# A hand-synchronised recommender tower: field gathers, 780 bilinear pair interactions in split bf16, and the three-layer MLP over four batch chunks

A Trainium2 kernel in raw Bass, reviewed for correctness before it was run.

## The reference

~~~python
import numpy as np
import jax
import jax.numpy as jnp
def _softmax(x, axis=-1):
    return jax.nn.softmax(x, axis=axis)
def _gelu(x):
    return jax.nn.gelu(x, approximate=True)
def _silu(x):
    return jax.nn.silu(x)
def _sigmoid(x):
    return jax.nn.sigmoid(x)
def _layernorm(x, axis=-1, eps=1e-05):
    m = jnp.mean(x, axis=axis, keepdims=True)
    v = jnp.var(x, axis=axis, keepdims=True)
    return (x - m) / jnp.sqrt(v + eps)
def _scatter_add(tgt, idx, src, axis=0):
    return tgt.at[idx].add(src)
def _segment_sum(src, seg, n):
    return jax.ops.segment_sum(src, seg, n)
kernel_name = 'mk_dlrm_tower_d1_rec_r8_9814b5'
def setup_inputs(seed: int=0):
    np.random.seed(seed)
    _w = jnp.asarray
    def _rec_inputs():
        import jax
        import jax.numpy as jnp
        _tk = jax.random.key(seed)
        dense_ctx = jax.random.normal(jax.random.fold_in(_tk, 190), (2048, 16), jnp.float32)
        ids = jnp.stack([jax.random.randint(jax.random.fold_in(_tk, 200 + f), (2048,), 0, v, jnp.int32) for f, v in enumerate([12500, 1250, 1000, 12500, 125000, 125000, 1000, 125000, 1250, 1000, 12500, 1250, 125000, 12500, 1250, 1000, 12500, 12500, 125000, 12500, 125000, 1000, 1000, 1000, 12500, 12500, 12500, 1250, 1000, 1000, 1000, 12500, 1000, 1250, 12500, 1000, 1000, 1250, 1000, 12500])], axis=1)
        tbl_0 = 0.05 * jax.random.normal(jax.random.fold_in(_tk, 500 + 0), (12500, 32), jnp.float32)
        tbl_1 = 0.05 * jax.random.normal(jax.random.fold_in(_tk, 500 + 1), (1250, 32), jnp.float32)
        tbl_2 = 0.05 * jax.random.normal(jax.random.fold_in(_tk, 500 + 2), (1000, 32), jnp.float32)
        tbl_3 = 0.05 * jax.random.normal(jax.random.fold_in(_tk, 500 + 3), (12500, 32), jnp.float32)
        tbl_4 = 0.05 * jax.random.normal(jax.random.fold_in(_tk, 500 + 4), (125000, 32), jnp.float32)
        tbl_5 = 0.05 * jax.random.normal(jax.random.fold_in(_tk, 500 + 5), (125000, 32), jnp.float32)
        tbl_6 = 0.05 * jax.random.normal(jax.random.fold_in(_tk, 500 + 6), (1000, 32), jnp.float32)
        tbl_7 = 0.05 * jax.random.normal(jax.random.fold_in(_tk, 500 + 7), (125000, 32), jnp.float32)
        tbl_8 = 0.05 * jax.random.normal(jax.random.fold_in(_tk, 500 + 8), (1250, 32), jnp.float32)
        tbl_9 = 0.05 * jax.random.normal(jax.random.fold_in(_tk, 500 + 9), (1000, 32), jnp.float32)
        tbl_10 = 0.05 * jax.random.normal(jax.random.fold_in(_tk, 500 + 10), (12500, 32), jnp.float32)
        tbl_11 = 0.05 * jax.random.normal(jax.random.fold_in(_tk, 500 + 11), (1250, 32), jnp.float32)
        tbl_12 = 0.05 * jax.random.normal(jax.random.fold_in(_tk, 500 + 12), (125000, 32), jnp.float32)
        tbl_13 = 0.05 * jax.random.normal(jax.random.fold_in(_tk, 500 + 13), (12500, 32), jnp.float32)
        tbl_14 = 0.05 * jax.random.normal(jax.random.fold_in(_tk, 500 + 14), (1250, 32), jnp.float32)
        tbl_15 = 0.05 * jax.random.normal(jax.random.fold_in(_tk, 500 + 15), (1000, 32), jnp.float32)
        tbl_16 = 0.05 * jax.random.normal(jax.random.fold_in(_tk, 500 + 16), (12500, 32), jnp.float32)
        tbl_17 = 0.05 * jax.random.normal(jax.random.fold_in(_tk, 500 + 17), (12500, 32), jnp.float32)
        tbl_18 = 0.05 * jax.random.normal(jax.random.fold_in(_tk, 500 + 18), (125000, 32), jnp.float32)
        tbl_19 = 0.05 * jax.random.normal(jax.random.fold_in(_tk, 500 + 19), (12500, 32), jnp.float32)
        tbl_20 = 0.05 * jax.random.normal(jax.random.fold_in(_tk, 500 + 20), (125000, 32), jnp.float32)
        tbl_21 = 0.05 * jax.random.normal(jax.random.fold_in(_tk, 500 + 21), (1000, 32), jnp.float32)
        tbl_22 = 0.05 * jax.random.normal(jax.random.fold_in(_tk, 500 + 22), (1000, 32), jnp.float32)
        tbl_23 = 0.05 * jax.random.normal(jax.random.fold_in(_tk, 500 + 23), (1000, 32), jnp.float32)
        tbl_24 = 0.05 * jax.random.normal(jax.random.fold_in(_tk, 500 + 24), (12500, 32), jnp.float32)
        tbl_25 = 0.05 * jax.random.normal(jax.random.fold_in(_tk, 500 + 25), (12500, 32), jnp.float32)
        tbl_26 = 0.05 * jax.random.normal(jax.random.fold_in(_tk, 500 + 26), (12500, 32), jnp.float32)
        tbl_27 = 0.05 * jax.random.normal(jax.random.fold_in(_tk, 500 + 27), (1250, 32), jnp.float32)
        tbl_28 = 0.05 * jax.random.normal(jax.random.fold_in(_tk, 500 + 28), (1000, 32), jnp.float32)
        tbl_29 = 0.05 * jax.random.normal(jax.random.fold_in(_tk, 500 + 29), (1000, 32), jnp.float32)
        tbl_30 = 0.05 * jax.random.normal(jax.random.fold_in(_tk, 500 + 30), (1000, 32), jnp.float32)
        tbl_31 = 0.05 * jax.random.normal(jax.random.fold_in(_tk, 500 + 31), (12500, 32), jnp.float32)
        tbl_32 = 0.05 * jax.random.normal(jax.random.fold_in(_tk, 500 + 32), (1000, 32), jnp.float32)
        tbl_33 = 0.05 * jax.random.normal(jax.random.fold_in(_tk, 500 + 33), (1250, 32), jnp.float32)
        tbl_34 = 0.05 * jax.random.normal(jax.random.fold_in(_tk, 500 + 34), (12500, 32), jnp.float32)
        tbl_35 = 0.05 * jax.random.normal(jax.random.fold_in(_tk, 500 + 35), (1000, 32), jnp.float32)
        tbl_36 = 0.05 * jax.random.normal(jax.random.fold_in(_tk, 500 + 36), (1000, 32), jnp.float32)
        tbl_37 = 0.05 * jax.random.normal(jax.random.fold_in(_tk, 500 + 37), (1250, 32), jnp.float32)
        tbl_38 = 0.05 * jax.random.normal(jax.random.fold_in(_tk, 500 + 38), (1000, 32), jnp.float32)
        tbl_39 = 0.05 * jax.random.normal(jax.random.fold_in(_tk, 500 + 39), (12500, 32), jnp.float32)
        _rk = jax.random.fold_in(_tk, 7)
        W_top1 = 0.0354441 * jax.random.normal(jax.random.fold_in(_tk, 801), (796, 512), jnp.float32)
        W_top2 = 0.0441942 * jax.random.normal(jax.random.fold_in(_tk, 802), (512, 256), jnp.float32)
        W_top3 = 0.0625 * jax.random.normal(jax.random.fold_in(_tk, 803), (256, 1), jnp.float32)
        b_top1 = jnp.zeros((512,), jnp.float32)
        b_top2 = jnp.zeros((256,), jnp.float32)
        return (dense_ctx, ids, tbl_0, tbl_1, tbl_2, tbl_3, tbl_4, tbl_5, tbl_6, tbl_7, tbl_8, tbl_9, tbl_10, tbl_11, tbl_12, tbl_13, tbl_14, tbl_15, tbl_16, tbl_17, tbl_18, tbl_19, tbl_20, tbl_21, tbl_22, tbl_23, tbl_24, tbl_25, tbl_26, tbl_27, tbl_28, tbl_29, tbl_30, tbl_31, tbl_32, tbl_33, tbl_34, tbl_35, tbl_36, tbl_37, tbl_38, tbl_39, W_top1, b_top1, W_top2, b_top2, W_top3)
    dense_ctx, ids, tbl_0, tbl_1, tbl_2, tbl_3, tbl_4, tbl_5, tbl_6, tbl_7, tbl_8, tbl_9, tbl_10, tbl_11, tbl_12, tbl_13, tbl_14, tbl_15, tbl_16, tbl_17, tbl_18, tbl_19, tbl_20, tbl_21, tbl_22, tbl_23, tbl_24, tbl_25, tbl_26, tbl_27, tbl_28, tbl_29, tbl_30, tbl_31, tbl_32, tbl_33, tbl_34, tbl_35, tbl_36, tbl_37, tbl_38, tbl_39, W_top1, b_top1, W_top2, b_top2, W_top3 = _rec_inputs()
    def _L0_rec_setup():
        import jax, jax.numpy as jnp
        import numpy as np
        NUM_FIELDS = 40
        _I_IDX, _J_IDX = np.triu_indices(NUM_FIELDS, k=1)
        key = jax.random.key(seed)
        k1, k2 = jax.random.split(key)
        batch, num_fields, embed_dim = (1024, NUM_FIELDS, 32)
        num_interactions = num_fields * (num_fields - 1) // 2
        embeddings = jax.random.normal(k1, (batch, num_fields, embed_dim), dtype=jnp.float32)
        W = jax.random.normal(k2, (num_interactions, embed_dim, embed_dim), dtype=jnp.float32)
        return {'embeddings': embeddings, 'W': W}
    _L0_rec_all = _L0_rec_setup()
    _L0_rec_in = {k: v for k, v in _L0_rec_all.items() if k in ('W',)}
    del _L0_rec_all
    return {'dense_ctx': dense_ctx, 'ids': ids, 'tbl_0': tbl_0, 'tbl_1': tbl_1, 'tbl_2': tbl_2, 'tbl_3': tbl_3, 'tbl_4': tbl_4, 'tbl_5': tbl_5, 'tbl_6': tbl_6, 'tbl_7': tbl_7, 'tbl_8': tbl_8, 'tbl_9': tbl_9, 'tbl_10': tbl_10, 'tbl_11': tbl_11, 'tbl_12': tbl_12, 'tbl_13': tbl_13, 'tbl_14': tbl_14, 'tbl_15': tbl_15, 'tbl_16': tbl_16, 'tbl_17': tbl_17, 'tbl_18': tbl_18, 'tbl_19': tbl_19, 'tbl_20': tbl_20, 'tbl_21': tbl_21, 'tbl_22': tbl_22, 'tbl_23': tbl_23, 'tbl_24': tbl_24, 'tbl_25': tbl_25, 'tbl_26': tbl_26, 'tbl_27': tbl_27, 'tbl_28': tbl_28, 'tbl_29': tbl_29, 'tbl_30': tbl_30, 'tbl_31': tbl_31, 'tbl_32': tbl_32, 'tbl_33': tbl_33, 'tbl_34': tbl_34, 'tbl_35': tbl_35, 'tbl_36': tbl_36, 'tbl_37': tbl_37, 'tbl_38': tbl_38, 'tbl_39': tbl_39, 'W_top1': W_top1, 'b_top1': b_top1, 'W_top2': W_top2, 'b_top2': b_top2, 'W_top3': W_top3, 'L0_rec_W': _L0_rec_in['W']}
def reference(dense_ctx, ids, tbl_0, tbl_1, tbl_2, tbl_3, tbl_4, tbl_5, tbl_6, tbl_7, tbl_8, tbl_9, tbl_10, tbl_11, tbl_12, tbl_13, tbl_14, tbl_15, tbl_16, tbl_17, tbl_18, tbl_19, tbl_20, tbl_21, tbl_22, tbl_23, tbl_24, tbl_25, tbl_26, tbl_27, tbl_28, tbl_29, tbl_30, tbl_31, tbl_32, tbl_33, tbl_34, tbl_35, tbl_36, tbl_37, tbl_38, tbl_39, W_top1, b_top1, W_top2, b_top2, W_top3, L0_rec_W):
    import jax
    import jax.numpy as jnp
    def _L0_rec_ref(embeddings, W):
        import jax, jax.numpy as jnp
        import numpy as np
        NUM_FIELDS = 40
        _I_IDX, _J_IDX = np.triu_indices(NUM_FIELDS, k=1)
        vi = embeddings[:, _I_IDX, :]
        vj = embeddings[:, _J_IDX, :]
        return jnp.einsum('bke,kef,bkf->bk', vi, W, vj)
    e = jnp.stack([tbl_0[ids[:, 0]], tbl_1[ids[:, 1]], tbl_2[ids[:, 2]], tbl_3[ids[:, 3]], tbl_4[ids[:, 4]], tbl_5[ids[:, 5]], tbl_6[ids[:, 6]], tbl_7[ids[:, 7]], tbl_8[ids[:, 8]], tbl_9[ids[:, 9]], tbl_10[ids[:, 10]], tbl_11[ids[:, 11]], tbl_12[ids[:, 12]], tbl_13[ids[:, 13]], tbl_14[ids[:, 14]], tbl_15[ids[:, 15]], tbl_16[ids[:, 16]], tbl_17[ids[:, 17]], tbl_18[ids[:, 18]], tbl_19[ids[:, 19]], tbl_20[ids[:, 20]], tbl_21[ids[:, 21]], tbl_22[ids[:, 22]], tbl_23[ids[:, 23]], tbl_24[ids[:, 24]], tbl_25[ids[:, 25]], tbl_26[ids[:, 26]], tbl_27[ids[:, 27]], tbl_28[ids[:, 28]], tbl_29[ids[:, 29]], tbl_30[ids[:, 30]], tbl_31[ids[:, 31]], tbl_32[ids[:, 32]], tbl_33[ids[:, 33]], tbl_34[ids[:, 34]], tbl_35[ids[:, 35]], tbl_36[ids[:, 36]], tbl_37[ids[:, 37]], tbl_38[ids[:, 38]], tbl_39[ids[:, 39]]], axis=1)
    z = _L0_rec_ref(e, L0_rec_W)
    z = z.reshape(z.shape[0], -1)
    h = jnp.concatenate([z, dense_ctx], axis=1)
    h = jnp.maximum(h @ W_top1 + b_top1, 0.0)
    h = jnp.maximum(h @ W_top2 + b_top2, 0.0)
    y = h @ W_top3
    return y
_drawn_inputs = setup_inputs
def setup_inputs(seed=0):
    import zlib
    import numpy as np
    out = dict(_drawn_inputs(seed))
    spreads = {'b_top1': (0.0, 0.1), 'b_top2': (0.0, 0.1)}
    factors = {}
    for name, (base, spread) in spreads.items():
        noise = np.random.default_rng([zlib.crc32(name.encode()), seed]).standard_normal(out[name].shape)
        drawn = base * np.exp(spread * noise) if base else spread * noise
        out[name] = jnp.asarray(drawn.astype(out[name].dtype))
    for name, factor in factors.items():
        out[name] = (out[name] * factor).astype(out[name].dtype)
    return out
~~~

## The kernel

A first version; none has passed the check yet.

The kernel computes the whole tower in four chunks of 512 samples. It gathers embedding rows by indirect DMA, transposes them on the tensor engine, and splits each value into three bf16 parts. The parts are stacked along the contraction so that one K=128 and one K=64 matmul approximate an fp32 product. One hundred units of two tiles cover all pairs. The vector engine multiplies each result by the second field, selection matmuls sum over the embedding dimension, and an fp32 MLP finishes each chunk. One shared step list orders the sync, tensor, scalar and vector engines, the first and last chunks are peeled from a loop, and the first four groups of the next chunk are prepared during the current one.

~~~python
from contextlib import ExitStack
import concourse.bass as bass
from concourse import mybir
from concourse.alu_op_type import AluOpType as ALU
F32 = mybir.dt.float32
BF16 = mybir.dt.bfloat16
I32 = mybir.dt.int32
ACT = mybir.ActivationFunctionType
P = 128
FIELDS = 40
DIM = 32
PER = P // DIM
GROUPS = FIELDS // PER
BATCH = 2048
CHUNK = 512
CHUNKS = BATCH // CHUNK
BT = CHUNK // P
DENSE = 16
UNITS = GROUPS * GROUPS
TILES = 2 * UNITS
BATCH_TILES = 4
REDUCTIONS = TILES // BATCH_TILES
PER_BLOCK = P // (BATCH_TILES * PER)
ZBLOCKS = -(-REDUCTIONS // PER_BLOCK)
ZLAST = 2 * BATCH_TILES * PER
H1, H2 = 512, 256
M1, M2 = H1 // P, H2 // P
GATHER_RING = 5
STACK_RING = 5
PRODUCT_RING = 4
PIECE_UNITS = 4
PIECES = UNITS // PIECE_UNITS
PCOLS = 2 * P * PIECE_UNITS
X_TILE = ((0, 0), (1, 0), (2, 0), (3, 2))
Y_TILE = ((0, 3), (1, 1), (2, 1), (3, 1))
def unit_of(u):
    n = int(u ** 0.5)
    k = u - n * n
    g = GROUPS - 1 - n
    return n, g, GROUPS - 1 - k // 2, k % 2
def chunk_order(first, last):
    before = {u: [] for u in range(UNITS + 1)}
    if first:
        pieces = iter(range(PIECES))
        def some(u, count):
            for _ in range(count):
                k = next(pieces, None)
                if k is not None:
                    before[u].append(("piece", k))
        def prepare(u, n):
            for part in ("turn", "rest", "low"):
                before[u].append((part, 0, n))
        some(0, 4)
        prepare(0, 0)
        some(0, 4)
        prepare(0, 1)
        some(1, 4)
        prepare(1, 2)
        some(4, 4)
        prepare(4, 3)
        for n in range(4, GROUPS):
            some(n * n - 4, 3)
            for i, part in enumerate(("turn", "rest", "low")):
                before[n * n - 4 + i].append((part, 0, n))
    else:
        for n in range(4, GROUPS):
            for i, part in enumerate(("turn", "rest", "low")):
                before[10 * (n - 3) + i].append((part, 0, n))
    if not last:
        for n in range(4):
            for i, part in enumerate(("turn", "rest", "low")):
                before[84 + 4 * n + i].append((part, 1, n))
    order = []
    for u in range(UNITS):
        order += before[u]
        order.append(("unit", u))
        if u % 2 == 1 and u >= 3:
            order.append(("sum", (u - 3) // 2))
        if u % 16 == 3 and u > 16:
            order.append(("zout", (u - 3) // 16 - 1))
    order += before[UNITS]
    order.append(("sum", REDUCTIONS - 1))
    order.append(("zout", ZBLOCKS - 1))
    order.append(("mlp", 0))
    return order
def tower(nc, dense_t, ids, tables, w_pairs, w1, b1, w2, b2, w3, select, ident, out):
    with ExitStack() as ctx:
        def sb(name, shape, dt):
            return ctx.enter_context(nc.sbuf_tensor(name, shape, dt))
        def ps(name, shape):
            return ctx.enter_context(nc.psum_tensor(name, shape, F32))
        def sem(name):
            return ctx.enter_context(nc.semaphore(name))
        w_main = sb("w_main", [P, TILES * P], BF16)
        w_fine = sb("w_fine", [P, UNITS * P], BF16)
        stack_main = sb("stack_main", [P, STACK_RING, PER, CHUNK], BF16)
        stack_fine = sb("stack_fine", [P, STACK_RING, PER // 2, CHUNK], BF16)
        gathered = sb("gathered", [P, GATHER_RING, BT, P], F32)
        emb = sb("emb", [P, GROUPS, CHUNK], F32)
        parts = sb("parts", [P, 2, 3, CHUNK], BF16)
        rest = sb("rest", [P, CHUNK], F32)
        prod = sb("prod", [P, 2 * PRODUCT_RING, CHUNK], F32)
        z = sb("z", [P, ZBLOCKS, CHUNK], F32)
        w1_sb = sb("w1_sb", [P, ZBLOCKS, H1], F32)
        w2_sb = sb("w2_sb", [P, M1, H2], F32)
        w3_sb = sb("w3_sb", [P, M2], F32)
        b1_sb = sb("b1_sb", [P, M1], F32)
        b2_sb = sb("b2_sb", [P, M2], F32)
        sel = sb("sel", [P, PER_BLOCK, DIM], F32)
        ident_sb = sb("ident_sb", [P, P], F32)
        idx = sb("idx", [P, 2, BT, FIELDS // 2], I32)
        shared = sb("shared", [P, 3 * PCOLS], F32)
        w_raw = shared[:, 0:2 * PCOLS].rearrange("p (k n) -> p k n", k=2)
        w_rest = shared[:, 2 * PCOLS:3 * PCOLS]
        h1 = shared[:, 0:M1 * CHUNK].rearrange("p (m n) -> p m n", m=M1)
        h2 = shared[:, M1 * CHUNK:(M1 + M2) * CHUNK].rearrange("p (m n) -> p m n", m=M2)
        t_ps = ps("t_ps", [P, 4, CHUNK])
        turn_ps = ps("turn_ps", [P, 2, CHUNK])
        z_ps = ps("z_ps", [P, 2, CHUNK])
        parts_dram = nc.dram_tensor("parts_scratch", [2, 3, PER, DIM, CHUNK], BF16).ap()
        consts_loaded = sem("consts_loaded")
        idx_loaded = [sem(f"idx_loaded{i}") for i in range(2)]
        gather_done = [sem(f"gather_done{i}") for i in range(GATHER_RING)]
        turned = sem("turned")
        high_ready = sem("high_ready")
        rest_ready = sem("rest_ready")
        middle_ready = sem("middle_ready")
        low_ready = sem("low_ready")
        parts_stored = [sem(f"parts_stored{i}") for i in range(2)]
        stacked = [sem(f"stacked{i}") for i in range(STACK_RING)]
        t_ready = sem("t_ready")
        p_ready = sem("p_ready")
        summed = sem("summed")
        z_out = sem("z_out")
        dense_loaded = sem("dense_loaded")
        raw_loaded = [sem(f"raw_loaded{i}") for i in range(2)]
        w_high = sem("w_high")
        w_rest_ready = sem("w_rest_ready")
        w_middle = sem("w_middle")
        w_ready = sem("w_ready")
        h1_ready = sem("h1_ready")
        a1_ready = sem("a1_ready")
        h2_ready = sem("h2_ready")
        a2_ready = sem("a2_ready")
        y_ready = sem("y_ready")
        y_copied = sem("y_copied")
        y_stored = sem("y_stored")
        N_CONST = 7
        def wait(eng, s, value):
            if not (isinstance(value, int) and value <= 0):
                eng.wait_ge(s, value)
        def chunks(eng, body):
            body(0, chunk_order(True, False))
            with eng.Fori(1, CHUNKS - 1) as c:
                body(c, chunk_order(False, False))
            body(CHUNKS - 1, chunk_order(False, True))
        block = ctx.enter_context(nc.Block())
        @block.sync
        def _(sp):
            def load_piece(k):
                wait(sp, w_ready, k - 1)
                for r in range(PER):
                    sp.dma_start(w_raw[DIM * r:DIM * (r + 1), k % 2, :],
                                 w_pairs[:, PCOLS * k:PCOLS * (k + 1)]).then_inc(raw_loaded[k % 2], 16)
            def load_idx(c, half):
                lo = (1 - half) * (FIELDS // 2)
                sp.dma_start(idx[:, half], ids[c, :, :, lo:lo + FIELDS // 2]).then_inc(idx_loaded[half], 16)
            def stack(c, n):
                ring, par = n % STACK_RING, n % 2
                wait(sp, low_ready, c * GROUPS + (n + 1))
                m = n - 2
                if m >= 0 or not isinstance(c, int) or c > 0:
                    cc, mm = (c, m) if m >= 0 else (c - 1, m + GROUPS)
                    wait(sp, stacked[mm % STACK_RING], cc * 256 + 128 * (mm // STACK_RING + 1))
                sp.dma_start(parts_dram[par].rearrange("k q e b -> (q e) k b"),
                             parts[:, par]).then_inc(parts_stored[par], 16)
                sp.wait_ge(parts_stored[par], c * 80 + 16 * (n // 2 + 1))
                if n >= STACK_RING:
                    wait(sp, t_ready, c * UNITS + (n - STACK_RING + 1) ** 2)
                else:
                    wait(sp, t_ready, (c - 1) * UNITS + (n + STACK_RING + 1) ** 2)
                for s, k in enumerate((0, 1, 0, 1)):
                    sp.dma_start(stack_main[DIM * s:DIM * (s + 1), ring],
                                 parts_dram[par, k].rearrange("q e b -> e q b")).then_inc(stacked[ring], 16)
                for half in range(2):
                    src = parts_dram[par].rearrange("k (v h) e b -> k h e v b", h=2)
                    for s, k in enumerate((2, 0)):
                        row = 64 * half + DIM * s
                        sp.dma_start(stack_fine[row:row + DIM, ring], src[k, half]).then_inc(stacked[ring], 16)
            load_idx(0, 0)
            sp.dma_start(ident_sb[:, :], ident).then_inc(consts_loaded, 16)
            load_piece(0)
            load_piece(1)
            load_idx(0, 1)
            sp.dma_start(sel[:, :, :], select).then_inc(consts_loaded, 16)
            sp.dma_start(w1_sb[:, :, :], w1).then_inc(consts_loaded, 16)
            sp.dma_start(w2_sb[:, :, :], w2).then_inc(consts_loaded, 16)
            sp.dma_start(w3_sb[:, :], w3).then_inc(consts_loaded, 16)
            sp.dma_start(b1_sb[:, :], b1).then_inc(consts_loaded, 16)
            sp.dma_start(b2_sb[:, :], b2).then_inc(consts_loaded, 16)
            def body(c, order):
                for step, *a in order:
                    if step == "piece" and a[0] + 2 < PIECES:
                        load_piece(a[0] + 2)
                    if step == "low":
                        dc, n = a
                        stack(c + dc, n)
                        if dc == 1 and n == 0:
                            load_idx(c + 1, 1)
                        if dc == 0 and n == 5:
                            wait(sp, h1_ready, c * M1)
                            sp.dma_start(z[ZLAST:ZLAST + DENSE, ZBLOCKS - 1, :],
                                         dense_t[c]).then_inc(dense_loaded, 16)
                            if order[-2] and ("turn", 1, 0) in order:
                                load_idx(c + 1, 0)
            chunks(sp, body)
        @block.gpsimd
        def _(pool):
            def gather(c, n):
                g, ring, half = GROUPS - 1 - n, n % GATHER_RING, n // GATHER_RING
                if n % GATHER_RING == 0:
                    pool.wait_ge(idx_loaded[half], c * 16 + 16)
                wait(pool, turned, c * GROUPS + (n - GATHER_RING + 1))
                for t in range(BT):
                    for q in range(PER):
                        f = PER * g + q
                        col = f - (1 - half) * (FIELDS // 2)
                        nc.gpsimd.indirect_dma_start(
                            gathered[:, ring, t, DIM * q:DIM * (q + 1)], None, tables[f],
                            bass.IndirectOffsetOnAxis(ap=idx[:, half, t, col:col + 1], axis=0),
                        ).then_inc(gather_done[ring], 16)
            for n in range(GROUPS):
                gather(0, n)
            with pool.Fori(1, CHUNKS) as c:
                for n in range(GROUPS):
                    gather(c, n)
        @block.tensor
        def _(pe):
            def turn(c, n):
                ring = n % GATHER_RING
                uses = 2 if GROUPS == 2 * GATHER_RING else 1
                pe.wait_ge(gather_done[ring], c * (uses * 256) + 256 * (n // GATHER_RING + 1))
                wait(pe, high_ready, c * GROUPS + (n - 1))
                for t in range(BT):
                    last = nc.tensor.transpose(turn_ps[:, n % 2, P * t:P * (t + 1)],
                                               gathered[:, ring, t, :], ident_sb[:, :])
                last.then_inc(turned, 1)
            def main(out_ap, tile, cols, ring, q):
                nc.tensor.matmul(out_ap, w_main[:, P * tile + cols.start:P * tile + cols.stop],
                                 stack_main[:, ring, q, :], start=True, stop=False)
            def fine(out_ap, u, half, cols, ring, q):
                rows = slice(64 * half, 64 * half + 64)
                return nc.tensor.matmul(out_ap, w_fine[rows, P * u + cols.start:P * u + cols.stop],
                                        stack_fine[rows, ring, q // 2, :], start=False, stop=True)
            def unit(c, u, first):
                n, g, h, v = unit_of(u)
                ring, slot = n % STACK_RING, 2 * (u % 2)
                if u == n * n:
                    pe.wait_ge(stacked[ring], c * 256 + 128 * (n // STACK_RING + 1))
                if first and u % PIECE_UNITS == 0:
                    pe.wait_ge(w_ready, u // PIECE_UNITS + 1)
                if u >= 2:
                    wait(pe, p_ready, c * UNITS + (u - 1))
                elif u == 0:
                    wait(pe, a2_ready, c * M2)
                else:
                    wait(pe, y_copied, c)
                if h != g:
                    for half in range(2):
                        main(t_ps[:, slot + half, :], 2 * u + half, slice(0, P), ring, 2 * v + half)
                    for half in range(2):
                        last = fine(t_ps[:, slot + half, :], u, half, slice(0, P), ring, 2 * v + half)
                else:
                    for half, blocks in enumerate((X_TILE, Y_TILE)):
                        for p, q in blocks:
                            cols = slice(DIM * p, DIM * (p + 1))
                            main(t_ps[cols, slot + half, :], 2 * u + half, cols, ring, q)
                        for p, q in blocks:
                            cols = slice(DIM * p, DIM * (p + 1))
                            last = fine(t_ps[cols, slot + half, :], u, half, cols, ring, q)
                last.then_inc(t_ready, 1)
            def sum_pairs(c, b):
                k, r = b // PER_BLOCK, b % PER_BLOCK
                pe.wait_ge(p_ready, c * UNITS + (2 * b + 2))
                if r == 0 and k >= 2:
                    pe.wait_ge(z_out, c * ZBLOCKS + (k - 1))
                for j in range(BATCH_TILES):
                    at = (BATCH_TILES * b + j) % (2 * PRODUCT_RING)
                    if k < ZBLOCKS - 1:
                        rows, which, start, stop = slice(DIM * j, DIM * (j + 1)), r, r == 0, r == PER_BLOCK - 1
                    else:
                        which = BATCH_TILES * r + j
                        rows, start, stop = slice(0, DIM), which == 0, which == PER_BLOCK - 1
                    last = nc.tensor.matmul(z_ps[rows, k % 2, :], sel[:, which, :], prod[:, at, :],
                                            start=start, stop=stop)
                last.then_inc(summed, 1)
            def mlp(c):
                pe.wait_ge(p_ready, c * UNITS + UNITS)
                for k in range(ZBLOCKS):
                    rows = P
                    if k == ZBLOCKS - 2:
                        pe.wait_ge(z_out, c * ZBLOCKS + (ZBLOCKS - 1))
                    elif k == ZBLOCKS - 1:
                        rows = ZLAST + DENSE
                        pe.wait_ge(z_out, c * ZBLOCKS + ZBLOCKS)
                        pe.wait_ge(dense_loaded, c * 16 + 16)
                    elif k == 0:
                        pe.wait_ge(z_out, c * ZBLOCKS + (ZBLOCKS - 2))
                    for m in range(M1):
                        last = nc.tensor.matmul(t_ps[:, m, :], w1_sb[0:rows, k, P * m:P * (m + 1)],
                                                z[0:rows, k, :], start=(k == 0), stop=(k == ZBLOCKS - 1))
                        if k == ZBLOCKS - 1:
                            last.then_inc(h1_ready, 1)
                pe.wait_ge(a1_ready, c * M1 + M1)
                for m in range(M2):
                    for k in range(M1):
                        last = nc.tensor.matmul(t_ps[:, m, :], w2_sb[:, k, P * m:P * (m + 1)], h1[:, k, :],
                                                start=(k == 0), stop=(k == M1 - 1))
                    last.then_inc(h2_ready, 1)
                pe.wait_ge(a2_ready, c * M2 + M2)
                for k in range(M2):
                    last = nc.tensor.matmul(t_ps[0:1, 2, :], w3_sb[:, k:k + 1], h2[:, k, :],
                                            start=(k == 0), stop=(k == M2 - 1))
                last.then_inc(y_ready, 1)
            pe.wait_ge(consts_loaded, 16 * N_CONST)
            def body(c, order):
                for step, *a in order:
                    if step == "turn":
                        turn(c + a[0], a[1])
                    elif step == "unit":
                        unit(c, a[0], isinstance(c, int) and c == 0)
                    elif step == "sum":
                        sum_pairs(c, a[0])
                    elif step == "mlp":
                        mlp(c)
            chunks(pe, body)
        @block.scalar
        def _(act):
            def high(c, n):
                g = GROUPS - 1 - n
                act.wait_ge(turned, c * GROUPS + (n + 1))
                wait(act, p_ready, (c - 1) * UNITS + min(83 + 2 * n, UNITS))
                nc.scalar.copy(emb[:, g, :], turn_ps[:, n % 2, :])
                wait(act, parts_stored[n % 2], c * 80 + 16 * (n // 2))
                nc.scalar.copy(parts[:, n % 2, 0, :], turn_ps[:, n % 2, :]).then_inc(high_ready, 1)
            def middle(c, n):
                act.wait_ge(rest_ready, c * GROUPS + (n + 1))
                nc.scalar.copy(parts[:, n % 2, 1, :], rest[:, :]).then_inc(middle_ready, 1)
            def piece(k):
                cols = slice(PCOLS * k, PCOLS * (k + 1))
                units = slice(PCOLS // 2 * k, PCOLS // 2 * (k + 1))
                raw = w_raw[:, k % 2, :]
                raw_t = raw.rearrange("p (u h n) -> p u h n", h=2, n=P)
                rest_t = w_rest.rearrange("p (u h n) -> p u h n", h=2, n=P)
                fine_t = w_fine[:, units].rearrange("p (u n) -> p u n", n=P)
                act.wait_ge(raw_loaded[k % 2], 64 * (k // 2 + 1))
                nc.scalar.copy(w_main[:, cols], raw)
                nc.scalar.copy(fine_t[64:96], raw_t[64:96, :, 1, :]).then_inc(w_high, 1)
                act.wait_ge(w_rest_ready, k + 1)
                nc.scalar.copy(w_main[64:128, cols], w_rest[64:128, :])
                nc.scalar.copy(fine_t[32:64], rest_t[32:64, :, 0, :]).then_inc(w_middle, 1)
            def zout(c, k):
                act.wait_ge(summed, c * REDUCTIONS + min(PER_BLOCK * (k + 1), REDUCTIONS))
                if k == 0:
                    wait(act, h1_ready, c * M1)
                rows = ZLAST if k == ZBLOCKS - 1 else P
                nc.scalar.copy(z[0:rows, k, :], z_ps[0:rows, k % 2, :]).then_inc(z_out, 1)
            def mlp(c):
                for m in range(M1):
                    act.wait_ge(h1_ready, c * M1 + (m + 1))
                    if m == 0:
                        wait(act, y_stored, c * 16)
                    nc.scalar.activation(h1[:, m, :], t_ps[:, m, :], ACT.Relu,
                                         bias=b1_sb[:, m:m + 1]).then_inc(a1_ready, 1)
                for m in range(M2):
                    act.wait_ge(h2_ready, c * M2 + (m + 1))
                    nc.scalar.activation(h2[:, m, :], t_ps[:, m, :], ACT.Relu,
                                         bias=b2_sb[:, m:m + 1]).then_inc(a2_ready, 1)
                act.wait_ge(y_ready, c + 1)
                nc.scalar.copy(h1[0:1, 0, :], t_ps[0:1, 2, :]).then_inc(y_copied, 1)
                act.wait_ge(y_copied, c + 1)
                act.dma_start(out[c], h1[0:1, 0, :]).then_inc(y_stored, 16)
            act.wait_ge(consts_loaded, 16 * N_CONST)
            def body(c, order):
                for step, *a in order:
                    if step == "turn":
                        high(c + a[0], a[1])
                    elif step == "rest":
                        middle(c + a[0], a[1])
                    elif step == "piece":
                        piece(a[0])
                    elif step == "zout":
                        zout(c, a[0])
                    elif step == "mlp":
                        mlp(c)
            chunks(act, body)
            act.wait_ge(y_stored, 16 * CHUNKS)
        @block.vector
        def _(dve):
            def rest_of(c, n):
                g = GROUPS - 1 - n
                dve.wait_ge(high_ready, c * GROUPS + (n + 1))
                nc.vector.tensor_tensor(rest[:, :], emb[:, g, :], parts[:, n % 2, 0, :],
                                        ALU.subtract).then_inc(rest_ready, 1)
            def low_of(c, n):
                dve.wait_ge(middle_ready, c * GROUPS + (n + 1))
                nc.vector.tensor_tensor(parts[:, n % 2, 2, :], rest[:, :], parts[:, n % 2, 1, :],
                                        ALU.subtract).then_inc(low_ready, 1)
            def piece(k):
                cols = slice(PCOLS * k, PCOLS * (k + 1))
                units = slice(PCOLS // 2 * k, PCOLS // 2 * (k + 1))
                main_t = w_main[:, cols].rearrange("p (u h n) -> p u h n", h=2, n=P)
                rest_t = w_rest.rearrange("p (u h n) -> p u h n", h=2, n=P)
                fine_t = w_fine[:, units].rearrange("p (u n) -> p u n", n=P)
                dve.wait_ge(w_high, k + 1)
                nc.vector.tensor_tensor(w_rest, w_raw[:, k % 2, :], w_main[:, cols],
                                        ALU.subtract).then_inc(w_rest_ready, 1)
                nc.vector.tensor_copy(fine_t[0:32], main_t[0:32, :, 0, :])
                dve.wait_ge(w_middle, k + 1)
                nc.vector.tensor_tensor(fine_t[96:128], rest_t[96:128, :, 1, :], main_t[96:128, :, 1, :],
                                        ALU.subtract)
                nc.vector.tensor_tensor(fine_t[32:64], rest_t[32:64, :, 0, :], fine_t[32:64],
                                        ALU.subtract).then_inc(w_ready, 1)
            def unit(c, u):
                _, _, h, _ = unit_of(u)
                dve.wait_ge(t_ready, c * UNITS + (u + 1))
                if u >= PRODUCT_RING:
                    dve.wait_ge(summed, c * REDUCTIONS + (u // 2 - 1))
                elif u % 2 == 0:
                    wait(dve, summed, (c - 1) * REDUCTIONS + (REDUCTIONS - 1 + u // 2))
                slot, at = 2 * (u % 2), 2 * (u % PRODUCT_RING)
                second = emb[:, h:h + 1, :].broadcast_to([P, 2, CHUNK])
                nc.vector.tensor_tensor(prod[:, at:at + 2, :], t_ps[:, slot:slot + 2, :], second,
                                        ALU.mult).then_inc(p_ready, 1)
            def body(c, order):
                for step, *a in order:
                    if step == "rest":
                        rest_of(c + a[0], a[1])
                    elif step == "low":
                        low_of(c + a[0], a[1])
                    elif step == "piece":
                        piece(a[0])
                    elif step == "unit":
                        unit(c, a[0])
            chunks(dve, body)
def pair_number(i, j):
    return i * FIELDS - i * (i + 1) // 2 + (j - i - 1)
def tile_pairs():
    tiles = []
    for u in range(UNITS):
        _, g, h, v = unit_of(u)
        f, s = PER * g, PER * h
        if h != g:
            for half in range(2):
                i = f + 2 * v + half
                tiles.append([(pair_number(i, s + p), False) for p in range(PER)])
        else:
            tiles.append([None, (pair_number(f, f + 1), False), (pair_number(f, f + 2), False),
                          (pair_number(f + 2, f + 3), False)])
            tiles.append([(pair_number(f, f + 3), True), None, (pair_number(f + 1, f + 2), False),
                          (pair_number(f + 1, f + 3), False)])
    return tiles
def z_row(t, p):
    block, t = divmod(t, BATCH_TILES * PER_BLOCK)
    if block < ZBLOCKS - 1:
        return block, DIM * (t % BATCH_TILES) + PER * (t // BATCH_TILES) + p
    return block, PER * t + p
def kernel(**inputs):
    import numpy as np
    import concourse.bacc as bacc
    from concourse.bass_utils import run_bass_kernel_spmd
    a = {k: np.asarray(v) for k, v in inputs.items()}
    pairs = a["L0_rec_W"]
    turned = pairs.transpose(0, 2, 1)
    w_pairs = np.zeros((DIM, TILES, PER, DIM), np.float32)
    w1 = np.zeros((P, ZBLOCKS, H1), np.float32)
    for t, blocks in enumerate(tile_pairs()):
        for p, what in enumerate(blocks):
            if what is None:
                continue
            k, is_turned = what
            w_pairs[:, t, p, :] = turned[k] if is_turned else pairs[k]
            block, row = z_row(t, p)
            w1[row, block] = a["W_top1"][k]
    w1[ZLAST:ZLAST + DENSE, ZBLOCKS - 1] = a["W_top1"][-DENSE:]
    select = np.zeros((P, PER_BLOCK, DIM), np.float32)
    for r in range(PER_BLOCK):
        for p in range(PER):
            select[DIM * p:DIM * (p + 1), r, PER * r + p] = 1.0
    arrays = {
        "dense_t": np.ascontiguousarray(a["dense_ctx"].reshape(CHUNKS, CHUNK, DENSE).transpose(0, 2, 1)),
        "ids": np.ascontiguousarray(a["ids"].reshape(CHUNKS, BT, P, FIELDS).transpose(0, 2, 1, 3)),
        "w_pairs": w_pairs.reshape(DIM, TILES * P),
        "w1": w1,
        "b1": np.ascontiguousarray(a["b_top1"].reshape(M1, P).T),
        "w2": np.ascontiguousarray(a["W_top2"].reshape(M1, P, H2).transpose(1, 0, 2)),
        "b2": np.ascontiguousarray(a["b_top2"].reshape(M2, P).T),
        "w3": np.ascontiguousarray(a["W_top3"].reshape(M2, P).T),
        "select": select,
        "ident": np.eye(P, dtype=np.float32),
    }
    for f in range(FIELDS):
        arrays[f"tbl_{f}"] = np.ascontiguousarray(a[f"tbl_{f}"])
    nc = bacc.Bacc("TRN2", target_bir_lowering=False, num_devices=1)
    aps = {k: nc.dram_tensor(k, v.shape, mybir.dt.from_np(v.dtype), kind="ExternalInput").ap()
           for k, v in arrays.items()}
    out = nc.dram_tensor("y", (CHUNKS, 1, CHUNK), F32, kind="ExternalOutput").ap()
    tower(nc, aps["dense_t"], aps["ids"], [aps[f"tbl_{f}"] for f in range(FIELDS)], aps["w_pairs"], aps["w1"],
          aps["b1"], aps["w2"], aps["b2"], aps["w3"], aps["select"], aps["ident"], out)
    r = run_bass_kernel_spmd(nc, [arrays], core_ids=[0])
    return r.results[0]["y"].reshape(BATCH, 1)
~~~

## The check

The check is the build for the chip, then a run in the instruction-level simulator with its race detector on. The run must end, and the outputs must be finite and agree with the reference within bounds. The ways it can end:

A. it passes
B. a data race: two accesses to the same memory (SBUF, PSUM or DRAM) that nothing orders, a PSUM bank conflict among them
C. a semaphore race: a wait that different increments can meet, or an increment or clear that is not ordered with a wait and can change what the wait sees
D. deadlock or hang: instructions wait on each other for ever, whether the build finds the cycle, the simulator stops, or the run times out
E. NaN or inf turns up in an output or on the way
F. wrong values: finite, but they differ from the reference by more than the check allows
G. a read of memory that was never written or still holds another tile's data, or an access out of bounds
H. the build refuses the kernel: no space, an operand or instruction that the hardware rules do not allow, or a check of the builder such as low-precision accumulation
I. the chip stops the program with an error

## The review, before the run

**Space.** The SBUF tensors add up to 210,080 bytes per partition, against about 212,992 usable on the Trainium skill's SBUF page. PSUM is 4+2+2 banks, exactly eight.

**Weights.** `load_piece(k)` waits `w_ready >= k-1`, so piece k-2 is consumed before its `w_raw` half is rewritten. Each piece adds 4×16=64 to `raw_loaded`, which matches `64 * (k // 2 + 1)`. The chain `w_high`, `w_rest_ready`, `w_middle`, `w_ready` orders every cross-engine access and every vector read of `w_rest`. `h1` and `h2` alias these buffers, but ScalarE writes them only after `h1_ready`, which follows PE's wait for `w_ready` 25.

**Gathers.** There are 16 DMAs per group, so 256 per use and 512 per ring slot per chunk; the PE wait agrees. Reuse waits `turned >= 10c+n-4`, which is group n-5, also across chunks. `idx` half 0 is reloaded after `stack(c,5)` and half 1 after `stack(c+1,0)`; both follow the turns that consumed the old gathers.

**Splitting.** `turn_ps` reuse needs `high_ready >= 10c+n-1`. `emb[g]` is last read at unit 81+2n+1 (unit 99 for n=9), which matches `min(83 + 2 * n, UNITS)`. `parts` is guarded by `parts_stored` at 80 per parity per chunk.

**Stacks.** Eight DMAs add 128, or 256 per slot per chunk. Scratch reuse waits for `stacked` of n-2, and the store is awaited before it is read back. Slot reuse waits for `(n-4)^2` in this chunk or `(n+6)^2` in the last one, the true end of the old user's units. Group n+5 cannot increment `stacked` before PE has passed its wait for n.

**Products and sums.** `prod` reuse waits `summed >= u//2-1`, the sum of unit u-4. At a chunk boundary 49+u//2 covers units 96+u. Slot `(4b+j)%8` equals `2*(u%4)+half`. `z_ps` block k waits for `z_out` of k-2. Groups open together in one bank lie in different 32-partition quadrants, so one `start` does not clear another's bits.

**MLP.** Unit 0 waits `a2_ready` (banks 0, 1) and unit 1 waits `y_copied` (bank 2); bank 3 is covered by `a1_ready`. ScalarE reads a bank only while PE writes a different one. The output row in `h1` is guarded by `y_stored`. Block 6 reads rows 0:48: 32 from `zout` and 16 from the dense DMA.

**Deadlock.** In the step list every wait points at an earlier step or an earlier action of the same step. Group n's `low` precedes unit n² (62 before 81 for n=9). Pieces run ahead of use: 19 exist by unit 12, enough through unit 75. Next-chunk preparation at units 84–98 needs at most `p_ready` 89.

**Layout and numerics.** `pair_number` matches triu order. The diagonal tiles hold 01, 02, 23, 03 (transposed), 12 and 13, each with the correct q parity for `stack_fine`. `z_row` matches the selection columns. Main and fine matmuls give (wh+wm)(xh+xm)+wh·xl+wl·xh, close to fp32.

**Least trust.** Two places remain.
- `rest` and `w_rest` are rewritten by the vector engine after its own reads with only program order between them. Every same-engine read of freshly written data does have a semaphore chain; only write-after-read relies on the in-order queue, which should be acceptable.
- The 32-column matmuls write PSUM at partition 96, in fp32 for the sums, with no explicit tile position. The skill's TensorE page allows start partitions 0/32/64/96, so only a stricter builder would refuse.

Register-valued waits such as `(c - 1) * UNITS + ...` and DRAM indices such as `ids[c]` also depend on the builder, but their values are right on every trip.

Chances: A 62%, B 9%, C 3%, D 4%, E 1%, F 5%, G 3%, H 12%, I 1%.

Forecast: A.

## The result

The version failed with a data race.

~~~text
RaceCondition: Single-core race (core 0)
WRITE(shared) without proper synchronization with prior op READ(shared) which is DVE instruction #4, but this WRITE is only synchronized with DVE instructions through #1.
Prior Instruction I-5516 : DVE TensorTensor out=[dt.bfloat16@w_fine_set+409600:[[12800, 32], [1, 512]]] in=[dt.float32@shared_set+100352:[[3072, 32], [256, 4], [1, 128]], dt.bfloat16@w_fine_set+409600:[[12800, 32], [1, 512]]] op=AluOpType.subtract  update:S[w_ready]++1
Current Instruction I-5518 : DVE TensorTensor wait:S[w_high]>=2 out=[dt.float32@shared_set+2048:[[3072, 128], [1, 1024]]] in=[dt.float32@shared_set+1024:[[3072, 128], [1, 1024]], dt.bfloat16@w_main_set+1024:[[25600, 128], [1, 1024]]] op=AluOpType.subtract  update:S[w_rest_ready]++1
~~~

## The repair

A later version passed the same check. Against the failing version:

~~~diff
--- before.py
+++ after.py
@@ -145,10 +145,15 @@
         y_ready = sem("y_ready")
         y_copied = sem("y_copied")
         y_stored = sem("y_stored")
+        passed = [sem("passed_sp"), sem("passed_pool")]
         N_CONST = 7
         def wait(eng, s, value):
             if not (isinstance(value, int) and value <= 0):
                 eng.wait_ge(s, value)
+        def wait_alone(eng, s, value):
+            wait(eng, s, value)
+            if not isinstance(value, int):
+                eng.sem_inc(passed[0] if eng is nc.sync else passed[1], 1)
         def chunks(eng, body):
             body(0, chunk_order(True, False))
             with eng.Fori(1, CHUNKS - 1) as c:
@@ -158,7 +163,7 @@
         @block.sync
         def _(sp):
             def load_piece(k):
-                wait(sp, w_ready, k - 1)
+                wait_alone(sp, w_ready, k - 1)
                 for r in range(PER):
                     sp.dma_start(w_raw[DIM * r:DIM * (r + 1), k % 2, :],
                                  w_pairs[:, PCOLS * k:PCOLS * (k + 1)]).then_inc(raw_loaded[k % 2], 16)
@@ -167,18 +172,18 @@
                 sp.dma_start(idx[:, half], ids[c, :, :, lo:lo + FIELDS // 2]).then_inc(idx_loaded[half], 16)
             def stack(c, n):
                 ring, par = n % STACK_RING, n % 2
-                wait(sp, low_ready, c * GROUPS + (n + 1))
+                wait_alone(sp, low_ready, c * GROUPS + (n + 1))
                 m = n - 2
                 if m >= 0 or not isinstance(c, int) or c > 0:
                     cc, mm = (c, m) if m >= 0 else (c - 1, m + GROUPS)
-                    wait(sp, stacked[mm % STACK_RING], cc * 256 + 128 * (mm // STACK_RING + 1))
+                    wait_alone(sp, stacked[mm % STACK_RING], cc * 256 + 128 * (mm // STACK_RING + 1))
                 sp.dma_start(parts_dram[par].rearrange("k q e b -> (q e) k b"),
                              parts[:, par]).then_inc(parts_stored[par], 16)
-                sp.wait_ge(parts_stored[par], c * 80 + 16 * (n // 2 + 1))
+                wait_alone(sp, parts_stored[par], c * 80 + 16 * (n // 2 + 1))
                 if n >= STACK_RING:
-                    wait(sp, t_ready, c * UNITS + (n - STACK_RING + 1) ** 2)
+                    wait_alone(sp, t_ready, c * UNITS + (n - STACK_RING + 1) ** 2)
                 else:
-                    wait(sp, t_ready, (c - 1) * UNITS + (n + STACK_RING + 1) ** 2)
+                    wait_alone(sp, t_ready, (c - 1) * UNITS + (n + STACK_RING + 1) ** 2)
                 for s, k in enumerate((0, 1, 0, 1)):
                     sp.dma_start(stack_main[DIM * s:DIM * (s + 1), ring],
                                  parts_dram[par, k].rearrange("q e b -> e q b")).then_inc(stacked[ring], 16)
@@ -208,7 +213,7 @@
                         if dc == 1 and n == 0:
                             load_idx(c + 1, 1)
                         if dc == 0 and n == 5:
-                            wait(sp, h1_ready, c * M1)
+                            wait_alone(sp, h1_ready, c * M1)
                             sp.dma_start(z[ZLAST:ZLAST + DENSE, ZBLOCKS - 1, :],
                                          dense_t[c]).then_inc(dense_loaded, 16)
                             if order[-2] and ("turn", 1, 0) in order:
@@ -219,8 +224,8 @@
             def gather(c, n):
                 g, ring, half = GROUPS - 1 - n, n % GATHER_RING, n // GATHER_RING
                 if n % GATHER_RING == 0:
-                    pool.wait_ge(idx_loaded[half], c * 16 + 16)
-                wait(pool, turned, c * GROUPS + (n - GATHER_RING + 1))
+                    wait_alone(pool, idx_loaded[half], c * 16 + 16)
+                wait_alone(pool, turned, c * GROUPS + (n - GATHER_RING + 1))
                 for t in range(BT):
                     for q in range(PER):
                         f = PER * g + q
@@ -400,6 +405,7 @@
             def rest_of(c, n):
                 g = GROUPS - 1 - n
                 dve.wait_ge(high_ready, c * GROUPS + (n + 1))
+                wait(dve, low_ready, c * GROUPS + n)
                 nc.vector.tensor_tensor(rest[:, :], emb[:, g, :], parts[:, n % 2, 0, :],
                                         ALU.subtract).then_inc(rest_ready, 1)
             def low_of(c, n):
@@ -413,6 +419,7 @@
                 rest_t = w_rest.rearrange("p (u h n) -> p u h n", h=2, n=P)
                 fine_t = w_fine[:, units].rearrange("p (u n) -> p u n", n=P)
                 dve.wait_ge(w_high, k + 1)
+                wait(dve, w_ready, k)
                 nc.vector.tensor_tensor(w_rest, w_raw[:, k % 2, :], w_main[:, cols],
                                         ALU.subtract).then_inc(w_rest_ready, 1)
                 nc.vector.tensor_copy(fine_t[0:32], main_t[0:32, :, 0, :])
~~~

## Which parts matter

Each of these was run through the same check:

- only the part of the repair at lines 148 to 148 (from `N_CONST = 7`) of the failing version: failed with a data race, as before
- only the part of the repair at lines 403 to 416 (from `nc.vector.tensor_tensor(rest[:, :], emb[:, g, :], parts[:, n % 2, 0, :`) of the failing version: passed the check

## Why

**The fault.** In the vector engine's `piece(k)`, `w_rest` is written by the first instruction and read by the last two. The last, `nc.vector.tensor_tensor(fine_t[32:64], rest_t[32:64, :, 0, :], fine_t[32:64],`, increments `w_ready`. The next piece overwrites `w_rest` after waiting only for `dve.wait_ge(w_high, k + 1)`. For the reported pair, no semaphore that the vector engine has waited on shows that its own last read has completed.

**How the message comes about.** The first chunk's step list opens with `some(0, 4)`, so pieces 0 and 1 are the vector engine's first work. Piece 0 issues four instructions:
- #1 subtracts into `w_rest`;
- #2 copies into `fine_t[0:32]`;
- #3 reads `rest_t[96:128]`;
- #4 reads `rest_t[32:64]`.

The addresses agree. `PCOLS` is 1024, so `w_rest` begins at column 2048 of `shared`. At 3072 columns per partition, partition 32 gives 98304 + 2048 = 100352, the prior instruction's input. The current instruction writes offset 2048, reads `w_raw` half 1 at offset 1024 and waits for `w_high` 2, so it is piece 1.

What `w_high` 2 proves can be traced back. ScalarE raises it in its own `piece(1)`, after `act.wait_ge(w_rest_ready, k + 1)` in `piece(0)`, which proves vector #1. It also waited for `raw_loaded[1]`, but `load_piece(1)` calls `wait(sp, w_ready, k - 1)` with 0, which emits no wait. The proof therefore ends at #1, as the tool says, and the read in #4 is unordered.

Later pieces are no better by the same chain. `load_piece(k)` proves `w_ready` k-1, the end of piece k-2, and ScalarE proves the first instruction of piece k-1. The last read of piece k-1 is outside both.

**The repair.** The line that addresses the reported race is `wait(dve, w_ready, k)` before the write. `w_ready` reaches k when the last instruction of piece k-1 completes, so the final read is finished before the overwrite. It cannot deadlock, because that increment comes earlier in the same engine's order. It is a real ordering edge, not a silencer.

**What the runs decide.** The part at lines 403 to 416 alone passed. That part holds two waits, the one above and `wait(dve, low_ready, c * GROUPS + n)` in `rest_of`. The part at line 148, which declares the `passed` semaphores, failed alone as before. The `wait_alone` calls and the `passed` semaphores are not in the passing part, so this race does not need them.

**What is not settled.** The two vector waits were not run apart, and the tool printed one race, on `w_rest`. The `rest` buffer has the same form on the page, but other chains may already order it. Between groups 0 and 1 of chunk 0, for example, ScalarE runs pieces 4 to 7 and waits for `w_rest_ready` 5. That increment follows `low_of` of group 0 in vector order, before ScalarE raises the `high_ready` on which the next `rest_of` waits. Whether the `low_ready` wait is needed at all is not run. Why the author added `wait_alone` is not shown by any run here.

## On a chip

Probably only the checker objects to the reported pair. By the model of held instructions on the Trainium skill's VectorE page, the write's inputs start in quadrant 0 while the preceding read's start in quadrant 1, so the write would begin only after earlier Vector instructions had finished. Nothing shown ran this kernel on a chip.

## The review in hindsight

The review found the cause and then dismissed it. It wrote that "`rest` and `w_rest` are rewritten by the vector engine after its own reads with only program order between them", and closed the point with "only write-after-read relies on the in-order queue, which should be acceptable". It gave B 9% and forecast A.

The unchecked assumption was that the race detector takes one engine's program order as ordering for a write after a read. No line of the code supports that, and the check was stated to have the detector on.

The code could have raised the odds before any run. The last read of `w_rest` increments `w_ready`, yet the vector engine never waits on `w_ready`; only sync (at k-1) and the tensor engine do. Walking piece 1 back through `w_high` and `w_rest_ready` ends at the first vector instruction of piece 0, three short of the last read.

The review also put `rest` and `w_rest` in one sentence without tracing either. A trace separates them: the only race reported is on `w_rest`, and `rest` has at least one chain through ScalarE's pieces.

## What to carry to other kernels

In a hand-synchronised kernel, treat a scratch buffer that one engine reads and then rewrites like any other reuse. Find the semaphore raised by the last read, and check that the rewriting instruction's waits reach it, directly or through other engines. This checker reported a same-engine write after read as a race when the chain of waits stopped at an earlier instruction. When the last reader already increments a semaphore, a wait on it by the same engine, at the count of that read, gives that edge; reads of the buffer by other engines have to be checked separately.
